# A change to a kernel

A Trainium2 kernel in Tile. Each change is traced through the code before it is run; then its result is given, and at the end why.

## The inputs

From the reference program:

~~~python
kernel_name = 'mk_adj_seq_d1_adj_256_870abe'
def setup_inputs(seed: int = 0):
    np.random.seed(seed)
    _w = jnp.asarray
    def _rec_inputs():
        import jax
        import jax.numpy as jnp
        _gk = jax.random.key(seed)
        x = -9.806e-05 + 1 * jax.random.normal(jax.random.fold_in(_gk, 1), (16, 1024, 256), jnp.float32)
        _a = jax.random.bernoulli(jax.random.fold_in(_gk, 2), 0.00390625, (1024, 1024))
        _a = jnp.logical_or(_a, jnp.swapaxes(_a, -1, -2))
        _a = jnp.logical_or(_a, jnp.eye(1024, dtype=bool))
        _af = _a.astype(jnp.float32)
        _af = _af * jax.random.uniform(jax.random.fold_in(_gk, 3), (1024, 1024), jnp.float32, 0.05, 0.189921)
        adj = _af
        return x, adj
    x, adj = _rec_inputs()
    def _L0_gnn_setup():
        import jax, jax.numpy as jnp
        import numpy as np
        B, C, D = (16, 128, 256)
        key = jax.random.key(seed)
        ks = jax.random.split(key, 12)
        s = 0.05
        return {'h_t': jax.random.normal(ks[0], (B, C, D), jnp.float32), 'A_a': jax.random.normal(ks[1], (C, C), jnp.float32) * s, 'A_m': jax.random.normal(ks[2], (C, C), jnp.float32) * s, 'W1': jax.random.normal(ks[3], (2 * D, D), jnp.float32) * s, 'b1': jax.random.normal(ks[4], (D,), jnp.float32) * s, 'W2': jax.random.normal(ks[5], (D, 1), jnp.float32) * s, 'b2': jax.random.normal(ks[6], (1,), jnp.float32) * s, 'Wa': jax.random.normal(ks[7], (D, D), jnp.float32) * s, 'ba': jax.random.normal(ks[8], (D,), jnp.float32) * s, 'Wm': jax.random.normal(ks[9], (D, D), jnp.float32) * s, 'bm': jax.random.normal(ks[10], (D,), jnp.float32) * s, 'beta1': jnp.float32(1.0), 'beta2': jnp.float32(1.0), 'beta3': jnp.float32(1.0)}
    _L0_gnn_all = _L0_gnn_setup()
    _L0_gnn_in = {k: v for k, v in _L0_gnn_all.items() if k in ('W1', 'b1', 'W2', 'b2', 'Wa', 'ba', 'Wm', 'bm', 'beta1', 'beta2', 'beta3', )}
    del _L0_gnn_all
    return {
        "x": x,
        "adj": adj,
        "L0_gnn_W1": _L0_gnn_in["W1"],
        "L0_gnn_b1": _L0_gnn_in["b1"],
        "L0_gnn_W2": _L0_gnn_in["W2"],
        "L0_gnn_b2": _L0_gnn_in["b2"],
        "L0_gnn_Wa": _L0_gnn_in["Wa"],
        "L0_gnn_ba": _L0_gnn_in["ba"],
        "L0_gnn_Wm": _L0_gnn_in["Wm"],
        "L0_gnn_bm": _L0_gnn_in["bm"],
        "L0_gnn_beta1": _L0_gnn_in["beta1"],
        "L0_gnn_beta2": _L0_gnn_in["beta2"],
        "L0_gnn_beta3": _L0_gnn_in["beta3"],
    }
~~~

## The kernel

This version passes the check below.

~~~python
from contextlib import ExitStack
import concourse.bass as bass
import concourse.tile as tile
from concourse import bass_isa, mybir
from concourse._compat import with_exitstack
from concourse.masks import make_identity
FP = mybir.dt.float32
FR = mybir.dt.float32r
I32 = mybir.dt.int32
AF = mybir.ActivationFunctionType
ALU = mybir.AluOpType
AX = mybir.AxisListType
P = 128
@with_exitstack
def kernel_body(
    ctx: ExitStack,
    tc: tile.TileContext,
    x: bass.AP,
    xT: bass.AP,
    adj: bass.AP,
    adjT: bass.AP,
    W1: bass.AP,
    b1: bass.AP,
    W2: bass.AP,
    b2: bass.AP,
    Wa: bass.AP,
    ba: bass.AP,
    Wm: bass.AP,
    bm: bass.AP,
    beta1: bass.AP,
    beta2: bass.AP,
    beta3: bass.AP,
    out: bass.AP,
):
    nc = tc.nc
    B, N, D = x.shape
    NT = N // P
    DC = D // P
    GB = 4
    NG = B // GB
    GD = GB * D
    W = 64
    NW = P // W
    TW = 5
    E = TW * P
    S = 24
    RC = 5 + S
    BIG = float(N * N)
    assert D == 256 and DC == 2 and NW == 2 and S % 8 == 0
    const = ctx.enter_context(tc.tile_pool(name="const", bufs=1))
    dram = ctx.enter_context(tc.tile_pool(name="dram", bufs=1, space=bass.MemoryType.DRAM))
    table = [dram.tile([N, 2 * GD], FP, name=f"table{g}") for g in range(NG)]
    who = [dram.tile([P, E], FP, name=f"who{w}") for w in range(NT * NW)]
    adj_flat = adjT.rearrange("v (u one) -> (v u) one", one=1)
    x_rows = x.rearrange("b n d -> n b d")
    xT_rows = xT.rearrange("b (c p) n -> p (b c) n", p=P)
    def load_rows(src, n, name):
        t = const.tile([P, n], FP, name=name)
        nc.scalar.dma_start(t, bass.AP(tensor=src.tensor, offset=src.offset, ap=[[0, P], [1, n]]))
        return t
    def load_weights(src, name):
        t = const.tile([P, DC, D], FP, name=name)
        nc.scalar.dma_start(t, src.rearrange("(c p) k -> p c k", p=P))
        return t
    w_u = load_weights(W1[0:D], "w_u")
    w_v = load_weights(W1[D:2 * D], "w_v")
    b1_b = load_rows(b1, D, "b1_b")
    w2_b = load_rows(W2, D, "w2_b")
    b2_b = load_rows(b2, 1, "b2_b")
    def iota(shape, pattern, base, step, name):
        t = const.tile(shape, FP, name=name)
        nc.gpsimd.iota(t, pattern=pattern, base=base, channel_multiplier=step,
                       allow_small_or_imprecise_dtypes=True)
        return t
    ident = const.tile([P, P], FP, name="ident")
    make_identity(nc, ident)
    ones = const.tile([P, 2], FP, name="ones")
    nc.vector.memset(ones[:, 0:1], 1.0)
    nc.vector.memset(ones[:, 1:2], -1.0)
    ukey = const.tile([P, N], FP, name="ukey")
    nc.vector.tensor_tensor_scan(ukey, ones[:, 0:1].to_broadcast([P, N]), ones[:, 1:2].to_broadcast([P, N]),
                                 float(N + 1), ALU.mult, ALU.add)
    slot = iota([P, E], [[1, E]], 0, 0, "slot")
    slot_of = iota([P, TW], [[P, TW]], 0, 1, "slot_of")
    nth = iota([P, S], [[1, S]], 0, 0, "nth")
    place = iota([P, W], [[1, W]], 0, 0, "place")
    row = iota([P, 1], [[0, 1]], 0, 1, "row")
    row_of = iota([P, NW, 2, W], [[W, NW], [0, 2], [1, W]], 0, 0, "row_of")
    mine = const.tile([P, NW, P], FP, name="mine")
    nc.vector.tensor_scalar(mine, row_of.rearrange("p w t v -> p w (t v)"), row, None, ALU.is_equal)
    before = const.tile([P, NW, P], FP, name="before")
    nc.vector.tensor_scalar(before, row_of.rearrange("p w t v -> p w (t v)"), row, None, ALU.is_gt)
    swap = const.tile([P, P], FR, name="swap")
    far = iota([P, NW, W], [[-W, NW], [1, W]], W, 0, "far")
    nc.vector.tensor_scalar(swap, far.rearrange("p w v -> p (w v)"), row, None, ALU.is_equal)
    late = const.tile([P, 1], FP, name="late")
    nc.vector.tensor_scalar(late, row, float(W), None, ALU.is_ge)
    nc.vector.tensor_scalar(before[:, 1, :], before[:, 1, :], late, None, ALU.mult)
    ahead = const.tile([P, NW, W], FP, name="ahead")
    for w in range(NW):
        nc.vector.tensor_copy(ahead[:, w, :], before[:, w, :W])
    uidx = const.tile([P, NT * NW, TW], I32, name="uidx")
    vidx = const.tile([P, NT * NW, TW], I32, name="vidx")
    val = const.tile([P, NT * NW, TW], FP, name="val")
    onehot = const.tile([P, NT * NW, TW, W], mybir.dt.bfloat16, name="onehot")
    thr = const.tile([P, NT], FP, name="thr")
    rest = const.tile([P, NT], FP, name="rest")
    nc.gpsimd.memset(val, 0.0)
    turns = const.tile([P, NT + 1], I32, name="turns")
    main = ctx.enter_context(ExitStack())
    gat = main.enter_context(tc.tile_pool(name="gat", bufs=1))
    one = main.enter_context(tc.tile_pool(name="one", bufs=1))
    big = main.enter_context(tc.tile_pool(name="big", bufs=2))
    pvp = main.enter_context(tc.tile_pool(name="pvp", bufs=NT))
    wk = main.enter_context(tc.tile_pool(name="wk", bufs=3))
    psc = main.enter_context(tc.tile_pool(name="psc", bufs=2, space=bass.MemoryType.PSUM))
    psa = main.enter_context(tc.tile_pool(name="psa", bufs=1, space=bass.MemoryType.PSUM))
    psm = main.enter_context(tc.tile_pool(name="psm", bufs=2, space=bass.MemoryType.PSUM))
    def small(name):
        return psm.tile([P, 512], FP, name="misc")
    def aside(vt):
        return psc.tile([P, GD], FP, name="pc") if vt < EARLY else small("pl")
    def lists(vt):
        key = big.tile([P, N], FP, name="key", bufs=2)
        nc.sync.dma_start(key, adjT[vt * P:(vt + 1) * P, :])
        yield
        R = wk.tile([P, RC], FP, name="R", bufs=2)
        top = R[:, 5:5 + S]
        count = wk.tile([P, 1], FP, name="count", bufs=2)
        unread = one.tile([P, N], mybir.dt.bfloat16, name="unread")
        nc.vector.scalar_tensor_tensor(key, key, 0.0, ukey, ALU.not_equal, ALU.mult)
        nc.scalar.activation(unread, key, AF.Sign, accum_out=count)
        for s in range(0, S, 8):
            yield
            nc.vector.max(top[:, s:s + 8], key)
            if s + 8 < S:
                nc.vector.scalar_tensor_tensor(key, key, top[:, s + 7:s + 8], key, ALU.is_lt, ALU.mult)
        used = wk.tile([P, S], FP, name="used", bufs=2)
        nc.vector.tensor_scalar(used, top, 0.0, None, ALU.is_gt, ALU.add, accum_out=R[:, 0:1])
        nc.vector.memset(R[:, 1:2], 0.0)
        nc.vector.tensor_scalar(R[:, 2:3], row, float(N), float(vt * P * N), ALU.mult, ALU.add)
        nc.vector.memset(R[:, 3:4], 1.0)
        nc.vector.scalar_tensor_tensor(R[:, 4:5], late, -float(W), row, ALU.mult, ALU.add)
        yield
        pw = aside(vt)
        for w in range(NW):
            nc.tensor.matmul(pw[:, w * RC:(w + 1) * RC], mine[:, w, :], R, start=True, stop=True)
        for w in range(NW):
            nc.tensor.matmul(pw[:, NW * RC + w:NW * RC + w + 1], before[:, w, :], R[:, 0:1], start=True, stop=True)
        nc.tensor.matmul(pw[:, NW * RC + NW:NW * RC + NW + 1], ahead.rearrange("p w v -> p (w v)"), R[:, 0:1],
                         start=True, stop=True)
        yield
        Rw = wk.tile([P, NW * RC + NW + 1], FP, name="Rw", bufs=2)
        nc.scalar.copy(Rw, pw[:, :NW * RC + NW + 1])
        held = wk.tile([P, 1], FP, name="held", bufs=2)
        nc.vector.tensor_scalar(held, Rw[:, NW * RC + NW:], -1.0, float(E), ALU.mult, ALU.add)
        nc.vector.tensor_scalar(held, held, 0.0, R[:, 0:1], ALU.max, ALU.min)
        nc.vector.tensor_tensor(rest[:, vt:vt + 1], count, held, ALU.subtract)
        none = wk.tile([P, 1], FP, name="none", bufs=2)
        nc.vector.tensor_scalar(none, held, 0.0, float(N + 1), ALU.is_equal, ALU.mult)
        nc.vector.tensor_scalar(held, held, -1.0, None, ALU.add)
        last = wk.tile([P, 1], FP, name="last", bufs=2)
        nc.vector.scalar_tensor_tensor(used, nth, held, top, ALU.is_equal, ALU.mult, accum_out=last)
        nc.vector.tensor_tensor(thr[:, vt:vt + 1], last, none, ALU.add)
        for w in range(NW):
            i = vt * NW + w
            Rv = Rw[:, w * RC:(w + 1) * RC]
            first = Rw[:, NW * RC + w:NW * RC + w + 1]
            nc.vector.tensor_tensor(Rv[:, 0:1], Rv[:, 0:1], first, ALU.add)
            nc.vector.tensor_copy(Rv[:, 1:2], first)
            early = wk.tile([P, E], FP, name="early", bufs=1)
            nc.vector.tensor_scalar(early, slot, Rv[:, 0:1], None, ALU.is_lt)
            mark = big.tile([P, E], FR, name="made", bufs=1)
            nc.vector.scalar_tensor_tensor(mark, slot, first, early, ALU.is_ge, ALU.mult)
            yield
            nc.sync.dma_start(who[i], mark.bitcast(FP))
            pe = aside(vt)
            for j in range(TW):
                nc.tensor.matmul(pe[:, j * RC:(j + 1) * RC], mark[0:W, j * P:(j + 1) * P].bitcast(FP), Rv[0:W, :],
                                 start=True, stop=True)
            yield
            L = wk.tile([P, TW, RC], FP, name="L", bufs=2)
            nc.scalar.copy(L, pe[:, :TW * RC].rearrange("p (j r) -> p j r", r=RC))
            s_of = wk.tile([P, TW], FP, name="s_of", bufs=2)
            nc.vector.tensor_tensor(s_of, slot_of, L[:, :, 1], ALU.subtract)
            eq = wk.tile([P, TW, S], FP, name="eq", bufs=2)
            nc.vector.tensor_tensor(eq, nth.unsqueeze(1).to_broadcast([P, TW, S]),
                                    s_of.unsqueeze(2).to_broadcast([P, TW, S]), ALU.is_equal)
            nc.vector.tensor_tensor(eq, eq, L[:, :, 5:], ALU.mult)
            k_of = wk.tile([P, TW], FP, name="k_of", bufs=2)
            nc.vector.tensor_reduce(k_of, eq, AX.X, ALU.add)
            nc.vector.tensor_scalar(uidx[:, i, :], k_of, -1.0, float(N), ALU.mult, ALU.add)
            nc.vector.tensor_tensor(k_of, L[:, :, 2], k_of, ALU.subtract)
            nc.vector.scalar_tensor_tensor(k_of, L[:, :, 3], -BIG, k_of, ALU.mult, ALU.add)
            nc.vector.tensor_scalar(vidx[:, i, :], k_of, BIG + N, None, ALU.add)
            nc.vector.tensor_tensor(onehot[:, i], place.unsqueeze(1).to_broadcast([P, TW, W]),
                                    L[:, :, 4:5].to_broadcast([P, TW, W]), ALU.is_equal)
            yield
            for j in range(TW):
                nc.gpsimd.indirect_dma_start(
                    out=val[:, i, j:j + 1], out_offset=None, in_=adj_flat,
                    in_offset=bass.IndirectOffsetOnAxis(ap=vidx[:, i, j:j + 1], axis=0),
                    bounds_check=N * N - 1, oob_is_err=False)
    def count_rest():
        longest = const.tile([P, NT], FP, name="longest")
        nc.gpsimd.partition_all_reduce(longest, rest, P, bass_isa.ReduceOp.max)
        most = const.tile([P, 1], FP, name="most")
        nc.vector.tensor_reduce(most, longest, AX.X, ALU.max)
        nc.vector.tensor_copy(turns[:, :NT], longest)
        nc.vector.tensor_copy(turns[:, NT:], most)
    due = {}
    def after(step, f):
        due.setdefault(step, []).append(f)
    pv, hTs = {}, {}
    def load_hT(k):
        g, nt = divmod(k, NT)
        if g < NG:
            hTs[k] = big.tile([P, GB, DC, P], FP, name="hT")
            nc.sync.dma_start(hTs[k].rearrange("p b c n -> p (b c) n"),
                              xT_rows[:, g * GB * DC:(g + 1) * GB * DC, nt * P:(nt + 1) * P])
    def rows(k):
        g, nt = divmod(k, NT)
        step = yield
        load_hT(k + 1)
        nc.scalar.dma_start(table[g][nt * P:(nt + 1) * P, GD:].rearrange("n (b d) -> n b d", b=GB),
                            x_rows[nt * P:(nt + 1) * P, g * GB:(g + 1) * GB, :])
        hT = hTs.pop(k)
        tab = big.tile([P, GD], FP, name="tab")
        for h in range(2):
            c = slice(2 * h * D, (2 * h + 2) * D)
            for wt in (w_u, w_v):
                p = small("p")
                for bb in range(2):
                    for i in range(DC):
                        nc.tensor.matmul(p[:, bb * D:(bb + 1) * D], hT[:, 2 * h + bb, i, :], wt[:, i, :],
                                         start=(i == 0), stop=(i == DC - 1))
                if wt is w_u:
                    nc.scalar.copy(tab[:, c], p)
                    if h == 1:
                        after(step + 1, lambda: nc.sync.dma_start(table[g][nt * P:(nt + 1) * P, :GD], tab))
                else:
                    def keep(h=h, c=c, p=p):
                        if h == 0:
                            pv[k] = pvp.tile([P, GD], FP, name="pv")
                        nc.vector.tensor_tensor(pv[k][:, c].rearrange("p (b d) -> p b d", b=2),
                                                p.rearrange("p (b d) -> p b d", b=2),
                                                b1_b.unsqueeze(1).to_broadcast([P, 2, D]), ALU.add)
                    after(step + 1, keep)
                if h == 0 or wt is w_u:
                    step = yield
    cuts = {}
    def halves(k):
        top = one.tile([P, GD], FR, name="top")
        nc.scalar.copy(top, pv[k])
        yield
        X = cuts[k] = big.tile([P, NW, GD], FR, name="X")
        low = one.tile([P, GD], FR, name="low")
        nc.vector.tensor_tensor(low, pv[k], top.bitcast(FP), ALU.subtract)
        for w in range(NW):
            s = slice(w * W, (w + 1) * W)
            nc.scalar.copy(X[s, w, :], pv[k][s])
            yield
        for h in range(2):
            c = slice(2 * h * D, (2 * h + 2) * D)
            pl = small("pl")
            nc.tensor.matmul(pl, swap, low[:, c], start=True, stop=True)
            for w in range(NW):
                s = slice((1 - w) * W, (2 - w) * W)
                nc.scalar.copy(X[s, w, c], pl[s])
            yield
        del pv[k]
    NF = 5
    fetched = []
    for i in range(NF):
        t = gat.tile([P, 2 * GD], FP, name=f"fetched{i}")
        nc.gpsimd.memset(t, 0.0)
        fetched.append(t)
    def chain(*gens):
        for gen in gens:
            yield from gen
    EARLY = 4
    engines = mybir.EngineType
    main.enter_context(tc.manual_schedule(
        engines={engines.PE, engines.DVE, engines.Activation, engines.Pool, engines.SP}))
    def do(step):
        for f in due.pop(step, ()):
            f()
    pair = [lists(0), lists(1)]
    next(pair[0])
    load_hT(0)
    next(pair[1])
    all_rows = chain(*[rows(k) for k in range(NG * NT)])
    next(all_rows)
    made = 2
    parts = None
    m = -4 * NT
    while m < 0 or any(pair):
        if m < 0:
            all_rows.send(m - 10)
        if m == 5 - 4 * NT:
            parts = halves(0)
        if parts:
            next(parts, None)
        for i in range(2):
            if pair[i] and not (m < 2 - 4 * NT and i == 1) and next(pair[i], 0) == 0:
                pair[i] = lists(made) if made < EARLY else None
                made += 1
                if pair[i]:
                    next(pair[i])
        do(m - 10)
        m += 1
    do(m - 10)
    w_a = load_weights(Wa, "w_a")
    w_m = load_weights(Wm, "w_m")
    bias = load_rows(bm, D, "bias")
    ba_b = load_rows(ba, D, "ba_b")
    be1 = load_rows(beta1, 1, "be1")
    be2 = load_rows(beta2, 1, "be2")
    be3 = load_rows(beta3, 1, "be3")
    nc.vector.tensor_scalar(ba_b, ba_b, be2, None, ALU.mult)
    nc.vector.scalar_tensor_tensor(bias, bias, be3, ba_b, ALU.mult, ALU.add)
    nc.vector.tensor_scalar(w_a, w_a, be2, None, ALU.mult)
    nc.vector.tensor_scalar(w_m, w_m, be3, None, ALU.mult)
    T = TW * NW
    BS = NG * NT
    def where(n):
        k, s = divmod(n, T)
        g, vt = divmod(k, NT)
        w, j = divmod(s, TW)
        return k, g, vt, w, j
    marks, pcs, accs, hbs, LTs, lefts = {}, {}, {}, {}, {}, {}
    def fetch(n):
        k, g, vt, w, j = where(n)
        nc.gpsimd.indirect_dma_start(
            out=fetched[n % NF], out_offset=None, in_=table[g],
            in_offset=bass.IndirectOffsetOnAxis(ap=uidx[:, vt * NW + w, j:j + 1], axis=0),
            bounds_check=N - 1, oob_is_err=False)
    def load_mark(q):
        marks[q] = big.tile([P, E], FR, name="mark")
        nc.sync.dma_start(marks[q].bitcast(FP), who[q % (NT * NW)])
    def expand(n):
        k, g, vt, w, j = where(n)
        pcs[n] = psc.tile([P, GD], FP, name="pc")
        for h in range(2):
            c = slice(2 * h * D, (2 * h + 2) * D)
            nc.tensor.matmul(pcs[n][:, c], marks[n // TW][:, j * P:(j + 1) * P], cuts[k][:, w, c],
                             start=True, stop=True)
    def left_adj(n):
        k, g, vt, w, j = where(n)
        i = vt * NW + w
        lefts[n] = wk.tile([P, GB, 2, W], FP, name="left")
        nc.scalar.activation(lefts[n][:, :, w, :], onehot[:, i, j, :].unsqueeze(1).to_broadcast([P, GB, W]),
                             AF.Copy, scale=val[:, i, j:j + 1])
    def gate(n):
        k, g, vt, w, j = where(n)
        t = big.tile([P, GB, D], FP, name="t")
        nc.vector.tensor_tensor(t, fetched[n % NF][:, :GD].rearrange("p (b d) -> p b d", b=GB),
                                pcs.pop(n).rearrange("p (b d) -> p b d", b=GB), ALU.add)
        sc = wk.tile([P, GB], FP, name="sc")
        for b in range(GB):
            nc.vector.scalar_tensor_tensor(t[:, b, :], t[:, b, :], 0.0, w2_b,
                                           ALU.max, ALU.mult, accum_out=sc[:, b:b + 1])
        gt = wk.tile([P, GB], FP, name="gt")
        nc.scalar.activation(gt, sc, AF.Sigmoid, bias=b2_b)
        for b in range(GB):
            nc.scalar.activation(lefts[n][:, b, 1 - w, :], lefts[n][:, b, w, :], AF.Copy, scale=gt[:, b:b + 1])
    def aggregate(n):
        k, g, vt, w, j = where(n)
        if j == 0:
            accs[n // TW] = psa.tile([P, GB, D], FP, name="acc")
        left, f = lefts.pop(n), fetched[n % NF]
        for b in range(GB):
            nc.tensor.matmul(accs[n // TW][:, b, :], left[:, b].rearrange("p k v -> p (k v)"),
                             f[:, GD + b * D:GD + (b + 1) * D],
                             start=(j == 0 and b % 2 == 0), stop=(j == TW - 1), skip_group_check=True)
    def window_end(q, step):
        k, w = divmod(q, NW)
        ev = one.tile([P, GB, D], FP, name="ev")
        nc.scalar.copy(ev, accs.pop(q))
        m0, a0 = w * W, (1 - w) * W
        def times_h():
            nc.vector.tensor_tensor(ev[m0:m0 + W], ev[m0:m0 + W], hbs[k][m0:m0 + W], ALU.mult)
        after(step + 1, times_h)
        def turn_over():
            if w == 0:
                LTs[k] = one.tile([P, GB * DC, 2, P], FP, name="LT")
            LT = LTs[k]
            for q in range(2):
                pt = small("pt")
                for i in range(4):
                    b, c = divmod(q * 4 + i, DC)
                    nc.tensor.transpose(pt[:, i * P:(i + 1) * P], ev[:, b, c * P:(c + 1) * P], ident)
                src = pt.rearrange("p (i s) -> p i s", i=4)
                nc.scalar.copy(LT[:, q * 4:q * 4 + 4, 0, w * W:(w + 1) * W], src[:, :, m0:m0 + W])
                nc.scalar.copy(LT[:, q * 4:q * 4 + 4, 1, w * W:(w + 1) * W], src[:, :, a0:a0 + W])
        return turn_over
    def block_end(k, step):
        g, vt = divmod(k, NT)
        hb = hbs[k]
        after(step + 1, lambda: nc.vector.scalar_tensor_tensor(
            hb, hb, be1, bias.unsqueeze(1).to_broadcast([P, GB, D]), ALU.mult, ALU.add))
        for h in range(2):
            pz = small("pz")
            for bb in range(2):
                b = 2 * h + bb
                for i, wt in enumerate((w_m, w_a)):
                    for c in range(DC):
                        nc.tensor.matmul(pz[:, bb * D:(bb + 1) * D], LTs[k][:, b * DC + c, i, :], wt[:, c, :],
                                         start=(i == 0 and c == 0), stop=(i == 1 and c == DC - 1))
                if bb == 0:
                    step = yield
            def add(h=h, pz=pz):
                nc.vector.tensor_tensor(hb[:, 2 * h:2 * h + 2, :], pz.rearrange("p (b d) -> p b d", b=2),
                                        hb[:, 2 * h:2 * h + 2, :], ALU.add)
            after(step + 1, add)
            if h == 1:
                after(step + 2, lambda: nc.sync.dma_start(
                    out[g * GB:(g + 1) * GB, vt * P:(vt + 1) * P, :].rearrange("b p d -> p b d"), hb))
            step = yield
        del hbs[k], LTs[k]
    more = chain(*[lists(vt) for vt in range(EARLY, NT)])
    turn = end = parts = None
    pieces = 4 * NT
    load_mark(0)
    load_mark(1)
    for n in range(2):
        expand(n)
    left_adj(0)
    for n in range(NF):
        fetch(n)
    total = BS * T
    for n in range(total + T):
        k, s = divmod(n, T)
        g, vt = divmod(k, NT)
        if s == 0:
            if k < BS:
                hbs[k] = big.tile([P, GB, D], FP, name="h_blk")
                nc.sync.dma_start(hbs[k], x_rows[vt * P:(vt + 1) * P, g * GB:(g + 1) * GB, :])
            parts = halves(k + 1) if k + 1 < BS else None
        if n % TW == TW - 2 and n + TW < total:
            load_mark(n // TW + 1)
        if 1 <= n <= total:
            aggregate(n - 1)
            if n - 1 + NF < total:
                fetch(n - 1 + NF)
        if n < total:
            gate(n)
            if n + 1 < total:
                left_adj(n + 1)
        do(n)
        if n % TW == 0 and 1 <= n <= total:
            turn = window_end(n // TW - 1, n)
        if n < total:
            next(more, None)
        if s in (2, 8) and turn:
            turn()
            turn = None
        if s == 3 and k > 0:
            end = block_end(k - 1, n)
            next(end)
        elif s in (4, 5, 6) and k > 0:
            end.send(n)
            if s == 6:
                next(end, None)
        if parts and s >= 1:
            next(parts, None)
        if pieces < 4 * min(g + 2, NG) * NT and (s in (0, 1, 7, 9) or s == 8 and vt % 2):
            pieces += 1
            try:
                all_rows.send(n)
            except StopIteration:
                pass
        if n + 2 < total:
            expand(n + 2)
        if n == 60:
            count_rest()
    assert not due and next(more, None) is None
    main.close()
    any_left = nc.values_load(turns[0:1, NT:NT + 1], min_val=0, max_val=N,
                              skip_runtime_bounds_check_because="a count of at most N")
    with tc.If(any_left > 0):
        with ExitStack() as s2:
            fb = s2.enter_context(tc.tile_pool(name="fb", bufs=1))
            fw = s2.enter_context(tc.tile_pool(name="fw", bufs=2))
            fps = s2.enter_context(tc.tile_pool(name="fps", bufs=1, space=bass.MemoryType.PSUM))
            for vt in range(NT):
                hb = fb.tile([P, B, D], FP, name="fb_h")
                nc.sync.dma_start(hb, x_rows[vt * P:(vt + 1) * P, :, :])
                pvb = fb.tile([P, B, D], FP, name="fb_pv")
                for b in range(B):
                    hT = fw.tile([P, DC, P], FP, name="fb_hT")
                    nc.sync.dma_start(hT, xT_rows[:, b * DC:(b + 1) * DC, vt * P:(vt + 1) * P])
                    pp = fps.tile([P, D], FP, name="fb_pp")
                    for c in range(DC):
                        nc.tensor.matmul(pp, hT[:, c, :], w_v[:, c, :], start=(c == 0), stop=(c == DC - 1))
                    nc.vector.tensor_tensor(pvb[:, b, :], pp, b1_b, ALU.add)
                adj_b = fb.tile([P, N], FP, name="fb_adj")
                nc.sync.dma_start(adj_b, adjT[vt * P:(vt + 1) * P, :])
                key = fb.tile([P, N], FP, name="fb_key")
                nc.vector.scalar_tensor_tensor(key, adj_b, 0.0, ukey, ALU.not_equal, ALU.mult)
                nc.vector.scalar_tensor_tensor(key, key, thr[:, vt:vt + 1], key, ALU.is_lt, ALU.mult)
                am = fb.tile([P, 2, B, D], FP, name="fb_am")
                nc.vector.memset(am, 0.0)
                f = fb.tile([P, 2 * GD], FP, name="fb_f")
                nc.vector.memset(f, 0.0)
                n_turns = nc.values_load(turns[0:1, vt:vt + 1], min_val=0, max_val=N,
                                         skip_runtime_bounds_check_because="a count of at most N")
                with tc.For_i(0, n_turns, 1):
                    top = fw.tile([P, 8], FP, name="fb_top")
                    nc.vector.max(top, key)
                    idx = fw.tile([P, 1], I32, name="fb_idx")
                    nc.vector.tensor_scalar(idx, top[:, 0:1], -1.0, float(N), ALU.mult, ALU.add)
                    v1 = fw.tile([P, 1], FP, name="fb_val")
                    pick = fw.tile([P, N], FP, name="fb_pick", bufs=1)
                    nc.vector.scalar_tensor_tensor(pick, ukey, top[:, 0:1], adj_b, ALU.is_equal, ALU.mult,
                                                   accum_out=v1)
                    nc.vector.scalar_tensor_tensor(key, key, top[:, 0:1], key, ALU.is_lt, ALU.mult)
                    for g in range(NG):
                        nc.gpsimd.indirect_dma_start(
                            out=f, out_offset=None, in_=table[g],
                            in_offset=bass.IndirectOffsetOnAxis(ap=idx, axis=0),
                            bounds_check=N - 1, oob_is_err=False)
                        sc = fw.tile([P, GB], FP, name="fb_sc")
                        for b in range(GB):
                            hid = fw.tile([P, D], FP, name="fb_hid")
                            nc.vector.tensor_tensor(hid, f[:, b * D:(b + 1) * D], pvb[:, g * GB + b, :], ALU.add)
                            nc.vector.scalar_tensor_tensor(hid, hid, 0.0, w2_b, ALU.max, ALU.mult,
                                                           accum_out=sc[:, b:b + 1])
                        wt = fw.tile([P, GB], FP, name="fb_wt")
                        nc.scalar.activation(wt, sc, AF.Sigmoid, bias=b2_b)
                        nc.vector.tensor_scalar(wt, wt, v1, None, ALU.mult)
                        for b in range(GB):
                            hu = f[:, GD + b * D:GD + (b + 1) * D]
                            gb = g * GB + b
                            nc.vector.scalar_tensor_tensor(am[:, 0, gb, :], hu, v1, am[:, 0, gb, :],
                                                           ALU.mult, ALU.add)
                            nc.vector.scalar_tensor_tensor(am[:, 1, gb, :], hu, wt[:, b:b + 1], am[:, 1, gb, :],
                                                           ALU.mult, ALU.add)
                nc.vector.tensor_tensor(am[:, 0], am[:, 0], hb, ALU.mult)
                ob = out[:, vt * P:(vt + 1) * P, :].rearrange("b p d -> p b d")
                nc.sync.dma_start(hb, ob)
                for b in range(B):
                    pt = fps.tile([P, 2, DC, P], FP, name="fb_pt")
                    lt = fw.tile([P, 2, DC, P], FP, name="fb_lt")
                    for k in range(2):
                        for c in range(DC):
                            nc.tensor.transpose(pt[:, k, c, :], am[:, k, b, c * P:(c + 1) * P], ident)
                    nc.vector.tensor_copy(lt, pt)
                    pz = fps.tile([P, D], FP, name="fb_pz")
                    for k, w in enumerate((w_m, w_a)):
                        for c in range(DC):
                            nc.tensor.matmul(pz, lt[:, k, c, :], w[:, c, :],
                                             start=(k == 0 and c == 0), stop=(k == 1 and c == DC - 1))
                    nc.vector.tensor_tensor(hb[:, b, :], pz, hb[:, b, :], ALU.add)
                nc.sync.dma_start(ob, hb)
_W = ["W1", "b1", "W2", "b2", "Wa", "ba", "Wm", "bm", "beta1", "beta2", "beta3"]
_OUTS = [((16, 1024, 256), "float32")]
def kernel(**inputs):
    import numpy as _np
    import concourse.bacc as _bacc
    import concourse.tile as _tile
    from concourse import mybir as _mybir
    from concourse.bass_utils import run_bass_kernel_spmd as _run
    nc = _bacc.Bacc("TRN2", target_bir_lowering=False, num_devices=1)
    x, adj = _np.asarray(inputs["x"]), _np.asarray(inputs["adj"])
    laid = {"x": x, "xT": x.transpose(0, 2, 1), "adj": adj, "adjT": adj.T}
    for name in _W:
        a = _np.asarray(inputs["L0_gnn_" + name])
        laid[name] = a if name in ("W1", "Wa", "Wm") else a.reshape(-1)
    arrays, args = {}, []
    for name, a in laid.items():
        a = _np.ascontiguousarray(a)
        arrays[f"in_{name}_dram"] = a
        args.append(nc.dram_tensor(f"in_{name}_dram", a.shape, _mybir.dt.from_np(a.dtype), kind="ExternalInput").ap())
    for i, (shape, dtype) in enumerate(_OUTS):
        dt = _mybir.dt.from_np(_np.dtype(dtype))
        args.append(nc.dram_tensor(f"out_{i}_dram", shape, dt, kind="ExternalOutput").ap())
    with _tile.TileContext(nc) as tc:
        kernel_body(tc, *args)
    r = _run(nc, [arrays], core_ids=[0])
    return r.results[0]["out_0_dram"]
~~~

## The check

Each version is built for the chip and then run in the instruction-level simulator with its race detector on. The run must end, and the outputs must be finite and agree with the reference within bounds. A version can fail by a data race, a semaphore race, a deadlock, NaN or inf, wrong values, a read of memory that it has not written, or a refusal by the build. The simulator fills memory that was never written with NaN and refuses most reads of bytes that still belong to an earlier tile. Tile gives a tile its slot at its first write; tiles of one tag take their slots in the order in which the code first writes them, while other ready work may be reordered; a deadlock over slots is found when the kernel is built.

## Change 1, to the kernel above

~~~diff
--- before.py
+++ after.py
@@ -3,7 +3,6 @@
 import concourse.tile as tile
 from concourse import bass_isa, mybir
 from concourse._compat import with_exitstack
-from concourse.masks import make_identity
 FP = mybir.dt.float32
 FR = mybir.dt.float32r
 I32 = mybir.dt.int32
@@ -50,7 +49,7 @@
     const = ctx.enter_context(tc.tile_pool(name="const", bufs=1))
     dram = ctx.enter_context(tc.tile_pool(name="dram", bufs=1, space=bass.MemoryType.DRAM))
     table = [dram.tile([N, 2 * GD], FP, name=f"table{g}") for g in range(NG)]
-    who = [dram.tile([P, E], FP, name=f"who{w}") for w in range(NT * NW)]
+    who = [dram.tile([W, E], FP, name=f"who{w}") for w in range(NT * NW)]
     adj_flat = adjT.rearrange("v (u one) -> (v u) one", one=1)
     x_rows = x.rearrange("b n d -> n b d")
     xT_rows = xT.rearrange("b (c p) n -> p (b c) n", p=P)
@@ -67,38 +66,38 @@
     b1_b = load_rows(b1, D, "b1_b")
     w2_b = load_rows(W2, D, "w2_b")
     b2_b = load_rows(b2, 1, "b2_b")
-    def iota(shape, pattern, base, step, name):
-        t = const.tile(shape, FP, name=name)
-        nc.gpsimd.iota(t, pattern=pattern, base=base, channel_multiplier=step,
-                       allow_small_or_imprecise_dtypes=True)
-        return t
-    ident = const.tile([P, P], FP, name="ident")
-    make_identity(nc, ident)
-    ones = const.tile([P, 2], FP, name="ones")
+    def fixed(shape, name, dt=FP):
+        return const.tile(shape, dt, name=name)
+    ones = fixed([P, 2], "ones")
     nc.vector.memset(ones[:, 0:1], 1.0)
     nc.vector.memset(ones[:, 1:2], -1.0)
-    ukey = const.tile([P, N], FP, name="ukey")
+    ukey = fixed([P, N], "ukey")
     nc.vector.tensor_tensor_scan(ukey, ones[:, 0:1].to_broadcast([P, N]), ones[:, 1:2].to_broadcast([P, N]),
                                  float(N + 1), ALU.mult, ALU.add)
-    slot = iota([P, E], [[1, E]], 0, 0, "slot")
-    slot_of = iota([P, TW], [[P, TW]], 0, 1, "slot_of")
-    nth = iota([P, S], [[1, S]], 0, 0, "nth")
-    place = iota([P, W], [[1, W]], 0, 0, "place")
-    row = iota([P, 1], [[0, 1]], 0, 1, "row")
-    row_of = iota([P, NW, 2, W], [[W, NW], [0, 2], [1, W]], 0, 0, "row_of")
-    mine = const.tile([P, NW, P], FP, name="mine")
-    nc.vector.tensor_scalar(mine, row_of.rearrange("p w t v -> p w (t v)"), row, None, ALU.is_equal)
-    before = const.tile([P, NW, P], FP, name="before")
-    nc.vector.tensor_scalar(before, row_of.rearrange("p w t v -> p w (t v)"), row, None, ALU.is_gt)
-    swap = const.tile([P, P], FR, name="swap")
-    far = iota([P, NW, W], [[-W, NW], [1, W]], W, 0, "far")
-    nc.vector.tensor_scalar(swap, far.rearrange("p w v -> p (w v)"), row, None, ALU.is_equal)
-    late = const.tile([P, 1], FP, name="late")
+    upto = fixed([P, E], "upto")
+    nc.vector.tensor_scalar(upto, ukey[:, :E], -1.0, float(N), ALU.mult, ALU.add)
+    rows32 = fixed([P, 32], "rows32")
+    nc.vector.transpose(rows32, upto[:, :32])
+    row = rows32[:, 0:1]
+    for q in range(1, P // 32):
+        sl = slice(32 * q, 32 * q + 32)
+        nc.vector.tensor_scalar(row[sl], row[sl], float(32 * q), None, ALU.add)
+    late = fixed([P, 1], "late")
     nc.vector.tensor_scalar(late, row, float(W), None, ALU.is_ge)
-    nc.vector.tensor_scalar(before[:, 1, :], before[:, 1, :], late, None, ALU.mult)
-    ahead = const.tile([P, NW, W], FP, name="ahead")
+    soon = fixed([P, 1], "soon")
+    nc.vector.tensor_scalar(soon, row, float(W), None, ALU.is_lt)
+    ahead = fixed([P, P], "ahead")
+    nc.vector.tensor_scalar(ahead[:, :W], upto[:, :W], row, None, ALU.is_gt)
+    nc.vector.tensor_scalar(ahead[:, W:], upto[:, W:P], row, late, ALU.is_gt, ALU.mult)
+    slot_of = fixed([P, NW, TW], "slot_of")
     for w in range(NW):
-        nc.vector.tensor_copy(ahead[:, w, :], before[:, w, :W])
+        nc.vector.tensor_scalar(slot_of[:, w, :], upto[:, :TW], float(P), row, ALU.mult, ALU.add)
+    swap = fixed([P, P], "swap", FR)
+    for w in range(NW):
+        nc.vector.tensor_scalar(swap[:, w * W:(w + 1) * W], upto[:, (1 - w) * W:(2 - w) * W], row, None, ALU.is_equal)
+    ident = fixed([P, P], "ident")
+    nc.vector.tensor_scalar(ident, upto[:, :P], row, None, ALU.is_equal)
+    slot, nth, place = upto, upto[:, :S], upto[:, :W]
     uidx = const.tile([P, NT * NW, TW], I32, name="uidx")
     vidx = const.tile([P, NT * NW, TW], I32, name="vidx")
     val = const.tile([P, NT * NW, TW], FP, name="val")
@@ -137,73 +136,69 @@
                 nc.vector.scalar_tensor_tensor(key, key, top[:, s + 7:s + 8], key, ALU.is_lt, ALU.mult)
         used = wk.tile([P, S], FP, name="used", bufs=2)
         nc.vector.tensor_scalar(used, top, 0.0, None, ALU.is_gt, ALU.add, accum_out=R[:, 0:1])
-        nc.vector.memset(R[:, 1:2], 0.0)
         nc.vector.tensor_scalar(R[:, 2:3], row, float(N), float(vt * P * N), ALU.mult, ALU.add)
         nc.vector.memset(R[:, 3:4], 1.0)
         nc.vector.scalar_tensor_tensor(R[:, 4:5], late, -float(W), row, ALU.mult, ALU.add)
         yield
         pw = aside(vt)
-        for w in range(NW):
-            nc.tensor.matmul(pw[:, w * RC:(w + 1) * RC], mine[:, w, :], R, start=True, stop=True)
-        for w in range(NW):
-            nc.tensor.matmul(pw[:, NW * RC + w:NW * RC + w + 1], before[:, w, :], R[:, 0:1], start=True, stop=True)
-        nc.tensor.matmul(pw[:, NW * RC + NW:NW * RC + NW + 1], ahead.rearrange("p w v -> p (w v)"), R[:, 0:1],
-                         start=True, stop=True)
-        yield
-        Rw = wk.tile([P, NW * RC + NW + 1], FP, name="Rw", bufs=2)
-        nc.scalar.copy(Rw, pw[:, :NW * RC + NW + 1])
+        nc.tensor.matmul(pw[:, 0:1], ahead, R[:, 0:1], start=True, stop=True)
+        yield
+        first = R[:, 1:2]
+        nc.vector.tensor_copy(first, pw[:, 0:1])
         held = wk.tile([P, 1], FP, name="held", bufs=2)
-        nc.vector.tensor_scalar(held, Rw[:, NW * RC + NW:], -1.0, float(E), ALU.mult, ALU.add)
+        nc.vector.tensor_scalar(held, first, -1.0, float(E), ALU.mult, ALU.add)
         nc.vector.tensor_scalar(held, held, 0.0, R[:, 0:1], ALU.max, ALU.min)
+        nc.vector.tensor_tensor(R[:, 0:1], R[:, 0:1], first, ALU.add)
         nc.vector.tensor_tensor(rest[:, vt:vt + 1], count, held, ALU.subtract)
+        early = wk.tile([P, E], FP, name="early", bufs=1)
+        nc.vector.tensor_scalar(early, slot, R[:, 0:1], None, ALU.is_lt)
         none = wk.tile([P, 1], FP, name="none", bufs=2)
         nc.vector.tensor_scalar(none, held, 0.0, float(N + 1), ALU.is_equal, ALU.mult)
         nc.vector.tensor_scalar(held, held, -1.0, None, ALU.add)
+        mark = big.tile([P, E], FP, name="made", bufs=1)
+        nc.vector.scalar_tensor_tensor(mark, slot, first, early, ALU.is_ge, ALU.mult)
         last = wk.tile([P, 1], FP, name="last", bufs=2)
         nc.vector.scalar_tensor_tensor(used, nth, held, top, ALU.is_equal, ALU.mult, accum_out=last)
         nc.vector.tensor_tensor(thr[:, vt:vt + 1], last, none, ALU.add)
-        for w in range(NW):
-            i = vt * NW + w
-            Rv = Rw[:, w * RC:(w + 1) * RC]
-            first = Rw[:, NW * RC + w:NW * RC + w + 1]
-            nc.vector.tensor_tensor(Rv[:, 0:1], Rv[:, 0:1], first, ALU.add)
-            nc.vector.tensor_copy(Rv[:, 1:2], first)
-            early = wk.tile([P, E], FP, name="early", bufs=1)
-            nc.vector.tensor_scalar(early, slot, Rv[:, 0:1], None, ALU.is_lt)
-            mark = big.tile([P, E], FR, name="made", bufs=1)
-            nc.vector.scalar_tensor_tensor(mark, slot, first, early, ALU.is_ge, ALU.mult)
-            yield
-            nc.sync.dma_start(who[i], mark.bitcast(FP))
-            pe = aside(vt)
-            for j in range(TW):
-                nc.tensor.matmul(pe[:, j * RC:(j + 1) * RC], mark[0:W, j * P:(j + 1) * P].bitcast(FP), Rv[0:W, :],
-                                 start=True, stop=True)
-            yield
-            L = wk.tile([P, TW, RC], FP, name="L", bufs=2)
-            nc.scalar.copy(L, pe[:, :TW * RC].rearrange("p (j r) -> p j r", r=RC))
-            s_of = wk.tile([P, TW], FP, name="s_of", bufs=2)
-            nc.vector.tensor_tensor(s_of, slot_of, L[:, :, 1], ALU.subtract)
-            eq = wk.tile([P, TW, S], FP, name="eq", bufs=2)
-            nc.vector.tensor_tensor(eq, nth.unsqueeze(1).to_broadcast([P, TW, S]),
-                                    s_of.unsqueeze(2).to_broadcast([P, TW, S]), ALU.is_equal)
-            nc.vector.tensor_tensor(eq, eq, L[:, :, 5:], ALU.mult)
-            k_of = wk.tile([P, TW], FP, name="k_of", bufs=2)
-            nc.vector.tensor_reduce(k_of, eq, AX.X, ALU.add)
-            nc.vector.tensor_scalar(uidx[:, i, :], k_of, -1.0, float(N), ALU.mult, ALU.add)
-            nc.vector.tensor_tensor(k_of, L[:, :, 2], k_of, ALU.subtract)
-            nc.vector.scalar_tensor_tensor(k_of, L[:, :, 3], -BIG, k_of, ALU.mult, ALU.add)
-            nc.vector.tensor_scalar(vidx[:, i, :], k_of, BIG + N, None, ALU.add)
-            nc.vector.tensor_tensor(onehot[:, i], place.unsqueeze(1).to_broadcast([P, TW, W]),
-                                    L[:, :, 4:5].to_broadcast([P, TW, W]), ALU.is_equal)
-            yield
+        yield
+        RR = wk.tile([P, NW, RC], FP, name="RR", bufs=2)
+        for w, mine in enumerate((soon, late)):
+            nc.vector.tensor_scalar(RR[:, w, :], R, mine, None, ALU.mult)
+            nc.sync.dma_start(who[vt * NW + w], mark[w * W:(w + 1) * W])
+        pe = aside(vt)
+        for j in range(TW):
+            nc.tensor.matmul(pe[:, j * NW * RC:(j + 1) * NW * RC], mark[:, j * P:(j + 1) * P],
+                             RR.rearrange("p w r -> p (w r)"), start=True, stop=True)
+        yield
+        M = NW * TW
+        L = wk.tile([P, M, RC], FP, name="L", bufs=2)
+        nc.scalar.copy(L.rearrange("p (w j) r -> p w j r", w=NW),
+                       pe[:, :M * RC].rearrange("p (j w r) -> p w j r", w=NW, r=RC))
+        s_of = wk.tile([P, M], FP, name="s_of", bufs=2)
+        nc.vector.tensor_tensor(s_of, slot_of.rearrange("p w j -> p (w j)"), L[:, :, 1], ALU.subtract)
+        eq = wk.tile([P, M, S], FP, name="eq", bufs=1)
+        nc.vector.tensor_tensor(eq, nth.unsqueeze(1).to_broadcast([P, M, S]),
+                                s_of.unsqueeze(2).to_broadcast([P, M, S]), ALU.is_equal)
+        nc.vector.tensor_tensor(eq, eq, L[:, :, 5:], ALU.mult)
+        k_of = wk.tile([P, M], FP, name="k_of", bufs=2)
+        nc.vector.tensor_reduce(k_of, eq, AX.X, ALU.add)
+        sl = slice(vt * NW, (vt + 1) * NW)
+        nc.vector.tensor_scalar(uidx[:, sl].rearrange("p w j -> p (w j)"), k_of, -1.0, float(N), ALU.mult, ALU.add)
+        nc.vector.tensor_tensor(k_of, L[:, :, 2], k_of, ALU.subtract)
+        nc.vector.scalar_tensor_tensor(k_of, L[:, :, 3], -BIG, k_of, ALU.mult, ALU.add)
+        nc.vector.tensor_scalar(vidx[:, sl].rearrange("p w j -> p (w j)"), k_of, BIG + N, None, ALU.add)
+        yield
+        nc.vector.tensor_tensor(onehot[:, sl].rearrange("p w j v -> p (w j) v"),
+                                place.unsqueeze(1).to_broadcast([P, M, W]),
+                                L[:, :, 4:5].to_broadcast([P, M, W]), ALU.is_equal)
+        for i in range(vt * NW, (vt + 1) * NW):
             for j in range(TW):
                 nc.gpsimd.indirect_dma_start(
                     out=val[:, i, j:j + 1], out_offset=None, in_=adj_flat,
                     in_offset=bass.IndirectOffsetOnAxis(ap=vidx[:, i, j:j + 1], axis=0),
                     bounds_check=N * N - 1, oob_is_err=False)
+    longest = const.tile([P, NT], FP, name="longest")
     def count_rest():
-        longest = const.tile([P, NT], FP, name="longest")
-        nc.gpsimd.partition_all_reduce(longest, rest, P, bass_isa.ReduceOp.max)
         most = const.tile([P, 1], FP, name="most")
         nc.vector.tensor_reduce(most, longest, AX.X, ALU.max)
         nc.vector.tensor_copy(turns[:, :NT], longest)
@@ -226,10 +221,19 @@
                             x_rows[nt * P:(nt + 1) * P, g * GB:(g + 1) * GB, :])
         hT = hTs.pop(k)
         tab = big.tile([P, GD], FP, name="tab")
-        for h in range(2):
-            c = slice(2 * h * D, (2 * h + 2) * D)
-            for wt in (w_u, w_v):
-                p = small("p")
+        def keep(c, p):
+            if c.start == 0:
+                pv[k] = pvp.tile([P, GD], FP, name="pv")
+            m = (c.stop - c.start) // D
+            nc.vector.tensor_tensor(pv[k][:, c].rearrange("p (b d) -> p b d", b=m),
+                                    p.rearrange("p (b d) -> p b d", b=m),
+                                    b1_b.unsqueeze(1).to_broadcast([P, m, D]), ALU.add)
+        for wt in (w_u, w_v):
+            for h in range(2):
+                c = slice(2 * h * D, (2 * h + 2) * D)
+                if wt is w_v and g == 0 and h == 0:
+                    both = psa.tile([P, GD], FP, name="acc")
+                p = both[:, c] if wt is w_v and g == 0 else small("p")
                 for bb in range(2):
                     for i in range(DC):
                         nc.tensor.matmul(p[:, bb * D:(bb + 1) * D], hT[:, 2 * h + bb, i, :], wt[:, i, :],
@@ -238,14 +242,10 @@
                     nc.scalar.copy(tab[:, c], p)
                     if h == 1:
                         after(step + 1, lambda: nc.sync.dma_start(table[g][nt * P:(nt + 1) * P, :GD], tab))
-                else:
-                    def keep(h=h, c=c, p=p):
-                        if h == 0:
-                            pv[k] = pvp.tile([P, GD], FP, name="pv")
-                        nc.vector.tensor_tensor(pv[k][:, c].rearrange("p (b d) -> p b d", b=2),
-                                                p.rearrange("p (b d) -> p b d", b=2),
-                                                b1_b.unsqueeze(1).to_broadcast([P, 2, D]), ALU.add)
-                    after(step + 1, keep)
+                elif g:
+                    after(step + 1, lambda c=c, p=p: keep(c, p))
+                elif h == 1:
+                    after(step + 1, lambda both=both: keep(slice(0, GD), both))
                 if h == 0 or wt is w_u:
                     step = yield
     cuts = {}
@@ -291,36 +291,42 @@
     next(pair[1])
     all_rows = chain(*[rows(k) for k in range(NG * NT)])
     next(all_rows)
-    made = 2
+    made, at = 2, 0
     parts = None
-    m = -4 * NT
-    while m < 0 or any(pair):
-        if m < 0:
-            all_rows.send(m - 10)
-        if m == 5 - 4 * NT:
+    OP = 4 * NT
+    for m in range(OP):
+        all_rows.send(m - OP - 10)
+        if m == 5:
             parts = halves(0)
         if parts:
             next(parts, None)
-        for i in range(2):
-            if pair[i] and not (m < 2 - 4 * NT and i == 1) and next(pair[i], 0) == 0:
+        for _ in range((m + 1) * 9 * EARLY // OP - m * 9 * EARLY // OP):
+            i = at % 2 if pair[at % 2] else (at + 1) % 2
+            at += 1
+            if pair[i] and next(pair[i], 0) == 0:
                 pair[i] = lists(made) if made < EARLY else None
                 made += 1
                 if pair[i]:
                     next(pair[i])
-        do(m - 10)
-        m += 1
-    do(m - 10)
-    w_a = load_weights(Wa, "w_a")
-    w_m = load_weights(Wm, "w_m")
-    bias = load_rows(bm, D, "bias")
-    ba_b = load_rows(ba, D, "ba_b")
-    be1 = load_rows(beta1, 1, "be1")
-    be2 = load_rows(beta2, 1, "be2")
-    be3 = load_rows(beta3, 1, "be3")
-    nc.vector.tensor_scalar(ba_b, ba_b, be2, None, ALU.mult)
-    nc.vector.scalar_tensor_tensor(bias, bias, be3, ba_b, ALU.mult, ALU.add)
-    nc.vector.tensor_scalar(w_a, w_a, be2, None, ALU.mult)
-    nc.vector.tensor_scalar(w_m, w_m, be3, None, ALU.mult)
+        do(m - OP - 10)
+        if m == OP - 8:
+            w_a = load_weights(Wa, "w_a")
+            w_m = load_weights(Wm, "w_m")
+            bias = load_rows(bm, D, "bias")
+            ba_b = load_rows(ba, D, "ba_b")
+            be1 = load_rows(beta1, 1, "be1")
+            be2 = load_rows(beta2, 1, "be2")
+            be3 = load_rows(beta3, 1, "be3")
+    for i in range(2):
+        for _ in pair[i] or ():
+            pass
+    do(-10)
+    def scale_late():
+        nc.vector.tensor_scalar(ba_b, ba_b, be2, None, ALU.mult)
+        nc.vector.scalar_tensor_tensor(bias, bias, be3, ba_b, ALU.mult, ALU.add)
+        nc.vector.tensor_scalar(w_a, w_a, be2, None, ALU.mult)
+        nc.vector.tensor_scalar(w_m, w_m, be3, None, ALU.mult)
+    after(3, scale_late)
     T = TW * NW
     BS = NG * NT
     def where(n):
@@ -337,7 +343,9 @@
             bounds_check=N - 1, oob_is_err=False)
     def load_mark(q):
         marks[q] = big.tile([P, E], FR, name="mark")
-        nc.sync.dma_start(marks[q].bitcast(FP), who[q % (NT * NW)])
+        src = who[q % (NT * NW)]
+        for h in range(2):
+            nc.scalar.dma_start(marks[q][h * W:(h + 1) * W].bitcast(FP), src)
     def expand(n):
         k, g, vt, w, j = where(n)
         pcs[n] = psc.tile([P, GD], FP, name="pc")
@@ -437,8 +445,6 @@
                 hbs[k] = big.tile([P, GB, D], FP, name="h_blk")
                 nc.sync.dma_start(hbs[k], x_rows[vt * P:(vt + 1) * P, g * GB:(g + 1) * GB, :])
             parts = halves(k + 1) if k + 1 < BS else None
-        if n % TW == TW - 2 and n + TW < total:
-            load_mark(n // TW + 1)
         if 1 <= n <= total:
             aggregate(n - 1)
             if n - 1 + NF < total:
@@ -447,10 +453,12 @@
             gate(n)
             if n + 1 < total:
                 left_adj(n + 1)
+        if n % TW == TW - 1 and n // TW + 2 < total // TW:
+            load_mark(n // TW + 2)
         do(n)
         if n % TW == 0 and 1 <= n <= total:
             turn = window_end(n // TW - 1, n)
-        if n < total:
+        if 0 < n < total and s != 8:
             next(more, None)
         if s in (2, 8) and turn:
             turn()
@@ -473,7 +481,8 @@
         if n + 2 < total:
             expand(n + 2)
         if n == 60:
-            count_rest()
+            nc.gpsimd.partition_all_reduce(longest, rest, P, bass_isa.ReduceOp.max)
+            after(n + 12, count_rest)
     assert not due and next(more, None) is None
     main.close()
     any_left = nc.values_load(turns[0:1, NT:NT + 1], min_val=0, max_val=N,
~~~

### Trace

1. The diff in order.
- The `make_identity` import goes; `who` tiles shrink from [128, 640] to [64, 640] in DRAM.
- The constants come from `ukey` through `upto`, `rows32`, `row`, `late`, `soon`, `ahead`, `slot_of`, `swap` and `ident`; the iotas, `mine` and `before` go.
- `lists`: one prefix matmul into `pw[:, 0:1]`, one `mark` (tag "made", bufs=1), a new `RR` [128, 2, 29], one `pe` group, and `L`, `eq`, `k_of` over M=10.
- `longest` moves out; the reduce is issued at n=60 and `count_rest` at 72.
- `rows`: order u, u, v, v; for g=0 the v products go to `psa` tag "acc".
- Opening loop: 32 steps, lists advanced through `at`; weight loads move in, `scale_late` goes to step 3.
- `load_mark`: two half loads on the scalar queue, issued at s%5==4, two windows ahead. `more` is skipped at n=0 and s=8.

2. Constants. The scan starts at 1025 and subtracts 1, so `ukey[0]`=1024 and `upto[0]`=0, `upto[639]`=639. `nc.vector.transpose(rows32, upto[:, :32])` works in 32x32 blocks, as the Trainium skill's VectorE page states, so partition 37 holds 5; the q=1 add makes it 37. Partition 127 gets 31+96. `row` is complete before its use as a scalar. `swap` column 0 compares 64 with `row`, column 64 compares 0, as `far` gave. `ident` is right.

3. Prefix. `ahead[:, W:]` is (c > row) * late, so c=70 sums rows 64..69; c=5 sums rows 0..4. Both equal the old `ahead`. Column 0 of `R` is written through `accum_out` before the matmul, and column 1 by the copy from PSUM before `RR`. No column stays unwritten.

4. Table layout. `pe` uses 5*58=290 columns, inside one 512-column bank. `RR[:, 0]` keeps rows 0..63 and `RR[:, 1]` rows 64..127, so one matmul over 128 rows gives each window its own rows. The copy maps (j, w) to (w, j), and `slot_of` has the same (w, j) order with value 128j+p. `held` uses the bare count before `R[:, 0:1]` gains `first`. The indices come out as before.

5. `who` and `load_mark`. `mark[w * W:(w + 1) * W]` is 64 rows into a 64-row DRAM tile; the two loads place the same rows in both halves, which is what the old duplicated `mine` produced. Shapes agree.

6. `rows` and "acc". Each generator takes four sends. For k=0, `both` is written at m=2 and 3 and read by `keep` at m=4; the next is written at m=6. For k=7 the matmuls end at m=31, `keep` comes in `do(-10)`, and the first `accs` write follows in the main loop. `halves(0)` starts at m=5 with `pv[0]` present. This holds.

7. Number of list advances. After priming, a list takes nine nexts: #1 key and count, #2, #3, #4 the maxima (with `used` in #4), #5 `pw`, #6 through `mark`, #7 `RR`, `who` DMA and `pe`, #8 `L` and the indices, #9 onehot and gathers. 4*9=36 equals `9 * EARLY`, so both pairs are exhausted by m=31.

8. Interleaving over bufs=1 tags. `i = at % 2` alternates strictly from at=0, since both lists are alive. List 0 reaches #6 at at=10, list 1 reaches #6 at at=11, and list 0 reaches #7 at at=12. Does the "made" slot survive this?
- at=10: DVE writes `mark` of list 0, which takes the only slot.
- at=11: DVE writes `mark` of list 1, the same tag. Its slot is free only when the readers of the first `mark` end: the two `who` DMAs and the five `pe` matmuls of list 0.
- at=12: DVE writes `RR` of list 0 with `tensor_scalar(RR[:, w, :], R, mine, ...)`, and then PE reads `mark` and `RR` into `pe`.

9. Could the matmuls run ahead of the DVE queue? Their moving operand is `RR` of list 0, which only those two DVE instructions write, and they stand after list 1's `mark`. The opening lies within `tc.manual_schedule(engines={engines.PE, engines.DVE, ...})`, so DVE keeps the code's order. The chain is: DVE `mark` (list 1) waits for PE `pe` (list 0), which waits for DVE `RR` (list 0), which stands behind DVE `mark` (list 1). It closes on itself.

10. Test against the kernel before. There list 1 ran two steps behind, and list 0's #9 wrote its second `mark` ahead in code of list 1's `pe` matmuls at the same step. Those matmuls needed only `mark` and `Rv`, both written by DVE in #6, before the blocked write. PE and SP could finish and free the slot. The new `RR` lies past the yield, so that escape is gone. The cycle does not depend on data or timing.

11. Other one-slot tags. `early` and `eq` are written and last read inside one segment, and `unread` is written once and never read, so they do not straddle a yield. The "pc" slots number two, with at most one held per list. `mark` in `load_mark` has two slots; window q+2 loads at s%5==4 after its predecessor's expands have been issued. SBUF shrinks through the dropped constants, and no new operand breaks an engine rule.

12. Weighing. Arithmetic, layouts and the "acc" reuse hold. The slot cycle on "made" is met on every schedule that respects the manual DVE order, in the first pair of lists, and slot cycles are found at build. The forecast is a deadlock.

Verdict before the run: it deadlocks (chance of passing: 4 in 100).

### Result

The version deadlocked.

~~~text
DeadlockException: Deadlock detected!
Tile made_321 (needed by I-322, InstTensorScalarPtr from kernel.py::159) is waiting for a slot of tag 'made' (without tag= or offset=, a tile's tag is its name) of pool 'big' (bufs=1); all of that tag's slots are held by made_300.
If the tiles on a line above must be live at the same time, raise bufs= for their tag or give some of them another tag.
  line 587, in kernel: with _tile.TileContext(nc) as tc:
~~~

## Trying a fix

Steps 8 and 9 found this: `made_321`, needed by I-322, is list 1's `mark`, and `made_300`, holding the only slot of 'made' in `big`, is list 0's. A repair must put list 0's `RR` ahead of list 1's `mark` in DVE order.

~~~diff
--- before.py
+++ after.py
@@ -161,8 +161,9 @@
         nc.vector.scalar_tensor_tensor(used, nth, held, top, ALU.is_equal, ALU.mult, accum_out=last)
         nc.vector.tensor_tensor(thr[:, vt:vt + 1], last, none, ALU.add)
-        yield
         RR = wk.tile([P, NW, RC], FP, name="RR", bufs=2)
         for w, mine in enumerate((soon, late)):
             nc.vector.tensor_scalar(RR[:, w, :], R, mine, None, ALU.mult)
+        yield
+        for w in range(NW):
             nc.sync.dma_start(who[vt * NW + w], mark[w * W:(w + 1) * W])
         pe = aside(vt)
~~~

Both columns of `R` are final before the moved lines. The matmuls into `pe` and the `who` DMAs of list 0 then need no later DVE write: both "pc" tiles of `pw` are read by then, and `RR` has two slots, so 'made' is freed. No space is added. The order is the same in the second pair, and later lists run singly. The remaining risk is a second slot cycle or a race in the reordered main loop that this deadlock hid. Chance of passing: 85 in 100.

The patched version passed the check.

The run confirms that the cycle is gone and that no second slot cycle or race was hidden in the main loop; a chip was not tried. The patch cures the fault: it moves only the two `RR` writes ahead of the yield. It keeps one "made" slot, so list 1's `mark` write still waits on DVE until list 0's `who` DMAs and `pe` matmuls are done. Nothing that the change set out to do is lost. The try's sentence that a repair must put `RR` ahead of list 1's `mark` is too strict: a second slot for 'made', which the message suggests, would break this cycle too if SBUF has room for it, since list 1's `mark` would then not wait for list 0's readers.

## Why change 1 failed

A one-slot tile's last readers may need nothing that the engine writing the tag's next tile has yet to do behind that write. The DVE order comes from `tc.manual_schedule`, and the interleaving from `i = at % 2`. Before the change, the readers' operands `mark` and `Rv` were complete before the yield, so SP and PE could release the slot without further DVE work.

On a chip. The build stops while the instructions are being ordered, so no program exists and nothing reaches a chip.

The trace in hindsight. The forecast of a deadlock was right, by the real cause: steps 8 and 9 decided it, and step 10 correctly names the escape that the old code had. Step 11's claim on `load_mark` holds on recount: `load_mark(2)` comes at n=4, and the last expand of window 0, `expand(4)`, was issued at n=2. One detail of step 10 is inexact: `Rv` was not written by DVE alone, since `nc.scalar.copy(Rw, pw[:, :NW * RC + NW + 1])` filled it and DVE then updated its columns 0 and 1. All of that stood before the blocked write, so the escape is real. The pass of the patched version settles the doubts on `who`, "acc" and the constants in the simulator.

To carry over. When a change puts a yield and a further write on the same in-order engine between a one-slot tile's write and its last reader, check whether an interleaved second generator writes that tag in between.
